# Software-pipeline reordering in the attention stage: TensorE runs the value product one trip later, ScalarE stores its output later within a trip

A Trainium2 kernel in raw Bass, reviewed for correctness before it was run.

## The reference

~~~python
import numpy as np
import jax
import jax.numpy as jnp
def _softmax(x, axis=-1):
    return jax.nn.softmax(x, axis=axis)
def _gelu(x):
    return jax.nn.gelu(x, approximate=True)
def _silu(x):
    return jax.nn.silu(x)
def _sigmoid(x):
    return jax.nn.sigmoid(x)
def _layernorm(x, axis=-1, eps=1e-05):
    m = jnp.mean(x, axis=axis, keepdims=True)
    v = jnp.var(x, axis=axis, keepdims=True)
    return (x - m) / jnp.sqrt(v + eps)
def _scatter_add(tgt, idx, src, axis=0):
    return tgt.at[idx].add(src)
def _segment_sum(src, seg, n):
    return jax.ops.segment_sum(src, seg, n)
kernel_name = 'mk_hybrid_d1_jaxref_r8_341682'
def setup_inputs(seed: int=0):
    np.random.seed(seed)
    _w = jnp.asarray
    def _L0_attn_a_setup():
        import jax, jax.numpy as jnp
        import numpy as np
        D_MODEL = 128
        D_STATE = 128
        D_CONV = 4
        EXPAND = 2
        HEADDIM = 128
        NGROUPS = 1
        CHUNK = 32
        D_INNER = EXPAND * D_MODEL
        NHEADS = D_INNER // HEADDIM
        D_IN_PROJ = 2 * D_INNER + 2 * NGROUPS * D_STATE + NHEADS
        CONV_DIM = D_INNER + 2 * NGROUPS * D_STATE
        DT_MIN, DT_MAX = (0.001, 0.02)
        EPS = 1e-05
        def _segsum(x):
            T = x.shape[-1]
            xc = jnp.cumsum(x, axis=-1)
            s = xc[..., :, None] - xc[..., None, :]
            mask = jnp.tril(jnp.ones((T, T), dtype=bool))
            return jnp.where(mask, s, -jnp.inf)
        def _mamba2_forward(u, W_in, conv_w, conv_b, dt_bias, A_log, D, norm_w, W_out):
            b, l, _ = u.shape
            h, p, n, cs, K = (NHEADS, HEADDIM, D_STATE, CHUNK, D_CONV)
            d_ssm = D_INNER
            zxbcdt = jnp.einsum('bld,ed->ble', u, W_in)
            z = zxbcdt[..., :d_ssm]
            xBC = zxbcdt[..., d_ssm:d_ssm + CONV_DIM]
            dt_raw = zxbcdt[..., d_ssm + CONV_DIM:]
            xp = jnp.pad(xBC, ((0, 0), (K - 1, 0), (0, 0)))
            xc = conv_b
            for k in range(K):
                xc = xc + xp[:, k:k + l, :] * conv_w[:, k]
            xc = jax.nn.silu(xc)
            x = xc[..., :d_ssm].reshape(b, l, h, p)
            Bmat = xc[..., d_ssm:d_ssm + n]
            Cmat = xc[..., d_ssm + n:]
            dt = jax.nn.softplus(dt_raw + dt_bias)
            A = -jnp.exp(A_log)
            dA = dt * A
            nc = l // cs
            xd = (x * dt[..., None]).reshape(b, nc, cs, h, p)
            Bn = Bmat.reshape(b, nc, cs, n)
            Cn = Cmat.reshape(b, nc, cs, n)
            Ac = jnp.moveaxis(dA.reshape(b, nc, cs, h), -1, 1)
            A_cs = jnp.cumsum(Ac, axis=-1)
            L = jnp.exp(_segsum(Ac))
            Y_diag = jnp.einsum('bcln,bcsn,bhcls,bcshp->bclhp', Cn, Bn, L, xd)
            decay_states = jnp.exp(A_cs[..., -1:] - A_cs)
            states = jnp.einsum('bcsn,bhcs,bcshp->bchpn', Bn, decay_states, xd)
            chunk_decay = jnp.exp(A_cs[..., -1])
            states_t = jnp.moveaxis(states, 1, 0)
            decay_t = jnp.moveaxis(chunk_decay, -1, 0)
            def step(carry, inp):
                s, d = inp
                new = carry * d[..., None, None] + s
                return (new, carry)
            _, prev_states = jax.lax.scan(step, jnp.zeros_like(states_t[0]), (states_t, decay_t))
            prev_states = jnp.moveaxis(prev_states, 0, 1)
            state_decay = jnp.exp(A_cs)
            Y_off = jnp.einsum('bcln,bchpn,bhcl->bclhp', Cn, prev_states, state_decay)
            Y = (Y_diag + Y_off).reshape(b, l, h, p) + x * D[None, None, :, None]
            y = Y.reshape(b, l, d_ssm)
            yg = y * jax.nn.silu(z)
            yg = yg * jax.lax.rsqrt(jnp.mean(yg * yg, axis=-1, keepdims=True) + EPS) * norm_w
            return jnp.einsum('bld,od->blo', yg, W_out)
        key = jax.random.key(seed)
        ks = jax.random.split(key, 8)
        u = jax.random.normal(ks[0], (4, 256, D_MODEL), dtype=jnp.float32)
        W_in = jax.random.normal(ks[1], (D_IN_PROJ, D_MODEL), dtype=jnp.float32) * D_MODEL ** (-0.5)
        conv_w = jax.random.normal(ks[2], (CONV_DIM, D_CONV), dtype=jnp.float32) * D_CONV ** (-0.5)
        conv_b = jnp.zeros((CONV_DIM,), dtype=jnp.float32)
        dt = jnp.exp(jax.random.uniform(ks[3], (NHEADS,)) * (np.log(DT_MAX) - np.log(DT_MIN)) + np.log(DT_MIN))
        dt_bias = dt + jnp.log(-jnp.expm1(-dt))
        A_log = jnp.log(jax.random.uniform(ks[4], (NHEADS,), minval=1.0, maxval=16.0))
        D = jnp.ones((NHEADS,), dtype=jnp.float32)
        norm_w = jnp.ones((D_INNER,), dtype=jnp.float32)
        W_out = jax.random.normal(ks[5], (D_MODEL, D_INNER), dtype=jnp.float32) * D_INNER ** (-0.5)
        return {'u': u, 'W_in': W_in, 'conv_w': conv_w, 'conv_b': conv_b, 'dt_bias': dt_bias, 'A_log': A_log, 'D': D, 'norm_w': norm_w, 'W_out': W_out}
    _L0_attn_a_in = _L0_attn_a_setup()
    def _L0_attn_b_setup():
        import jax, jax.numpy as jnp
        import numpy as np
        NUM_HEADS = 16
        D_MODEL = 128
        D_HEAD = D_MODEL // NUM_HEADS
        TOP_K = 64
        key = jax.random.key(seed)
        k0, k1, k2 = jax.random.split(key, 3)
        B, S = (2, 256)
        x = jax.random.normal(k0, (B, S, D_MODEL), dtype=jnp.float32)
        w_qkv_w = jax.random.normal(k1, (3 * D_MODEL, D_MODEL), dtype=jnp.float32) * (1.0 / np.sqrt(D_MODEL))
        w_qkv_b = jnp.zeros((3 * D_MODEL,), dtype=jnp.float32)
        w_out_w = jax.random.normal(k2, (D_MODEL, D_MODEL), dtype=jnp.float32) * (1.0 / np.sqrt(D_MODEL))
        w_out_b = jnp.zeros((D_MODEL,), dtype=jnp.float32)
        return {'x': x, 'w_qkv_w': w_qkv_w, 'w_qkv_b': w_qkv_b, 'w_out_w': w_out_w, 'w_out_b': w_out_b}
    _L0_attn_b_in = _L0_attn_b_setup()
    def _L0_ffn_setup():
        import jax, jax.numpy as jnp
        import numpy as np
        B, T, D = (2, 256, 128)
        E, K, FF = (8, 2, 512)
        def _reference_tuple_inner(x, gate_w, gate_b, w1, b1, w2, b2):
            n_experts = w1.shape[0]
            gate_logits = x @ gate_w + gate_b
            topk_vals, topk_idx = jax.lax.top_k(gate_logits, K)
            topk_w = jax.nn.softmax(topk_vals, axis=-1)
            onehot = jax.nn.one_hot(topk_idx, n_experts, dtype=x.dtype)
            comb = jnp.sum(onehot * topk_w[..., None], axis=2)
            h = jax.nn.gelu(jnp.einsum('btd,edf->ebtf', x, w1) + b1[:, None, None, :], approximate=False)
            y = jnp.einsum('ebtf,efd->ebtd', h, w2) + b2[:, None, None, :]
            output = jnp.einsum('ebtd,bte->btd', y, comb)
            expert_counts = jnp.sum(onehot, axis=(0, 1, 2)).astype(jnp.float32)
            return (output, gate_logits, topk_idx, expert_counts)
        key = jax.random.key(seed)
        ks = jax.random.split(key, 4)
        scale = 0.02
        return {'x': jax.random.normal(ks[0], (B, T, D), jnp.float32), 'gate_w': jax.random.normal(ks[1], (D, E), jnp.float32) * scale, 'gate_b': jnp.zeros((E,), jnp.float32), 'w1': jax.random.normal(ks[2], (E, D, FF), jnp.float32) * scale, 'b1': jnp.zeros((E, FF), jnp.float32), 'w2': jax.random.normal(ks[3], (E, FF, D), jnp.float32) * scale, 'b2': jnp.zeros((E, D), jnp.float32)}
    _L0_ffn_in = _L0_ffn_setup()
    _d = {'L0_attn_a_u': _L0_attn_a_in['u'], 'L0_attn_a_W_in': _L0_attn_a_in['W_in'], 'L0_attn_a_conv_w': _L0_attn_a_in['conv_w'], 'L0_attn_a_conv_b': _L0_attn_a_in['conv_b'], 'L0_attn_a_dt_bias': _L0_attn_a_in['dt_bias'], 'L0_attn_a_A_log': _L0_attn_a_in['A_log'], 'L0_attn_a_D': _L0_attn_a_in['D'], 'L0_attn_a_norm_w': _L0_attn_a_in['norm_w'], 'L0_attn_a_W_out': _L0_attn_a_in['W_out'], 'L0_attn_b_w_qkv_w': _L0_attn_b_in['w_qkv_w'], 'L0_attn_b_w_qkv_b': _L0_attn_b_in['w_qkv_b'], 'L0_attn_b_w_out_w': _L0_attn_b_in['w_out_w'], 'L0_attn_b_w_out_b': _L0_attn_b_in['w_out_b'], 'L0_ffn_gate_w': _L0_ffn_in['gate_w'], 'L0_ffn_gate_b': _L0_ffn_in['gate_b'], 'L0_ffn_w1': _L0_ffn_in['w1'], 'L0_ffn_b1': _L0_ffn_in['b1'], 'L0_ffn_w2': _L0_ffn_in['w2'], 'L0_ffn_b2': _L0_ffn_in['b2']}
    _x0 = _d['L0_attn_a_u']
    _d['L0_attn_a_u'] = jax.random.normal(jax.random.fold_in(jax.random.key(seed), 1), (1, 2048, 128), dtype=_x0.dtype)
    del _x0
    return _d
def reference(L0_attn_a_u, L0_attn_a_W_in, L0_attn_a_conv_w, L0_attn_a_conv_b, L0_attn_a_dt_bias, L0_attn_a_A_log, L0_attn_a_D, L0_attn_a_norm_w, L0_attn_a_W_out, L0_attn_b_w_qkv_w, L0_attn_b_w_qkv_b, L0_attn_b_w_out_w, L0_attn_b_w_out_b, L0_ffn_gate_w, L0_ffn_gate_b, L0_ffn_w1, L0_ffn_b1, L0_ffn_w2, L0_ffn_b2):
    def _L0_attn_a_ref(u, W_in, conv_w, conv_b, dt_bias, A_log, D, norm_w, W_out):
        import jax, jax.numpy as jnp
        import numpy as np
        D_MODEL = 128
        D_STATE = 128
        D_CONV = 4
        EXPAND = 2
        HEADDIM = 128
        NGROUPS = 1
        CHUNK = 32
        D_INNER = EXPAND * D_MODEL
        NHEADS = D_INNER // HEADDIM
        D_IN_PROJ = 2 * D_INNER + 2 * NGROUPS * D_STATE + NHEADS
        CONV_DIM = D_INNER + 2 * NGROUPS * D_STATE
        DT_MIN, DT_MAX = (0.001, 0.02)
        EPS = 1e-05
        def _segsum(x):
            T = x.shape[-1]
            xc = jnp.cumsum(x, axis=-1)
            s = xc[..., :, None] - xc[..., None, :]
            mask = jnp.tril(jnp.ones((T, T), dtype=bool))
            return jnp.where(mask, s, -jnp.inf)
        def _mamba2_forward(u, W_in, conv_w, conv_b, dt_bias, A_log, D, norm_w, W_out):
            b, l, _ = u.shape
            h, p, n, cs, K = (NHEADS, HEADDIM, D_STATE, CHUNK, D_CONV)
            d_ssm = D_INNER
            zxbcdt = jnp.einsum('bld,ed->ble', u, W_in)
            z = zxbcdt[..., :d_ssm]
            xBC = zxbcdt[..., d_ssm:d_ssm + CONV_DIM]
            dt_raw = zxbcdt[..., d_ssm + CONV_DIM:]
            xp = jnp.pad(xBC, ((0, 0), (K - 1, 0), (0, 0)))
            xc = conv_b
            for k in range(K):
                xc = xc + xp[:, k:k + l, :] * conv_w[:, k]
            xc = jax.nn.silu(xc)
            x = xc[..., :d_ssm].reshape(b, l, h, p)
            Bmat = xc[..., d_ssm:d_ssm + n]
            Cmat = xc[..., d_ssm + n:]
            dt = jax.nn.softplus(dt_raw + dt_bias)
            A = -jnp.exp(A_log)
            dA = dt * A
            nc = l // cs
            xd = (x * dt[..., None]).reshape(b, nc, cs, h, p)
            Bn = Bmat.reshape(b, nc, cs, n)
            Cn = Cmat.reshape(b, nc, cs, n)
            Ac = jnp.moveaxis(dA.reshape(b, nc, cs, h), -1, 1)
            A_cs = jnp.cumsum(Ac, axis=-1)
            L = jnp.exp(_segsum(Ac))
            Y_diag = jnp.einsum('bcln,bcsn,bhcls,bcshp->bclhp', Cn, Bn, L, xd)
            decay_states = jnp.exp(A_cs[..., -1:] - A_cs)
            states = jnp.einsum('bcsn,bhcs,bcshp->bchpn', Bn, decay_states, xd)
            chunk_decay = jnp.exp(A_cs[..., -1])
            states_t = jnp.moveaxis(states, 1, 0)
            decay_t = jnp.moveaxis(chunk_decay, -1, 0)
            def step(carry, inp):
                s, d = inp
                new = carry * d[..., None, None] + s
                return (new, carry)
            _, prev_states = jax.lax.scan(step, jnp.zeros_like(states_t[0]), (states_t, decay_t))
            prev_states = jnp.moveaxis(prev_states, 0, 1)
            state_decay = jnp.exp(A_cs)
            Y_off = jnp.einsum('bcln,bchpn,bhcl->bclhp', Cn, prev_states, state_decay)
            Y = (Y_diag + Y_off).reshape(b, l, h, p) + x * D[None, None, :, None]
            y = Y.reshape(b, l, d_ssm)
            yg = y * jax.nn.silu(z)
            yg = yg * jax.lax.rsqrt(jnp.mean(yg * yg, axis=-1, keepdims=True) + EPS) * norm_w
            return jnp.einsum('bld,od->blo', yg, W_out)
        return _mamba2_forward(u, W_in, conv_w, conv_b, dt_bias, A_log, D, norm_w, W_out)
    def _L0_attn_b_ref(x, w_qkv_w, w_qkv_b, w_out_w, w_out_b):
        import jax, jax.numpy as jnp
        import numpy as np
        NUM_HEADS = 16
        D_MODEL = 128
        D_HEAD = D_MODEL // NUM_HEADS
        TOP_K = 64
        B, S, _ = x.shape
        qkv = x @ w_qkv_w.T + w_qkv_b
        qkv = qkv.reshape(B, S, NUM_HEADS, 3, D_HEAD)
        qkv = qkv.transpose(0, 2, 1, 3, 4)
        q, k, v = (qkv[..., 0, :], qkv[..., 1, :], qkv[..., 2, :])
        scores = jnp.einsum('bhqd,bhkd->bhqk', q, k) / np.sqrt(D_HEAD)
        _, idx = jax.lax.top_k(scores, TOP_K)
        knn_mask = jnp.zeros(scores.shape, dtype=bool).at[jnp.arange(B)[:, None, None, None], jnp.arange(NUM_HEADS)[None, :, None, None], jnp.arange(S)[None, None, :, None], idx].set(True)
        logits = jnp.where(knn_mask, scores, -jnp.inf)
        attn_w = jax.nn.softmax(logits, axis=-1)
        attn = jnp.einsum('bhqk,bhkd->bhqd', attn_w, v)
        attn = attn.transpose(0, 2, 1, 3).reshape(B, S, D_MODEL)
        return x + attn @ w_out_w.T + w_out_b
    def _L0_ffn_ref(x, gate_w, gate_b, w1, b1, w2, b2):
        import jax, jax.numpy as jnp
        import numpy as np
        B, T, D = (2, 256, 128)
        E, K, FF = (8, 2, 512)
        def _reference_tuple_inner(x, gate_w, gate_b, w1, b1, w2, b2):
            n_experts = w1.shape[0]
            gate_logits = x @ gate_w + gate_b
            topk_vals, topk_idx = jax.lax.top_k(gate_logits, K)
            topk_w = jax.nn.softmax(topk_vals, axis=-1)
            onehot = jax.nn.one_hot(topk_idx, n_experts, dtype=x.dtype)
            comb = jnp.sum(onehot * topk_w[..., None], axis=2)
            h = jax.nn.gelu(jnp.einsum('btd,edf->ebtf', x, w1) + b1[:, None, None, :], approximate=False)
            y = jnp.einsum('ebtf,efd->ebtd', h, w2) + b2[:, None, None, :]
            output = jnp.einsum('ebtd,bte->btd', y, comb)
            expert_counts = jnp.sum(onehot, axis=(0, 1, 2)).astype(jnp.float32)
            return (output, gate_logits, topk_idx, expert_counts)
        return _reference_tuple_inner(x, gate_w, gate_b, w1, b1, w2, b2)[0]
    x = L0_attn_a_u
    x = x + _L0_attn_a_ref(_layernorm(x, axis=-1), L0_attn_a_W_in, L0_attn_a_conv_w, L0_attn_a_conv_b, L0_attn_a_dt_bias, L0_attn_a_A_log, L0_attn_a_D, L0_attn_a_norm_w, L0_attn_a_W_out)
    x = x + _L0_ffn_ref(_layernorm(x, axis=-1), L0_ffn_gate_w, L0_ffn_gate_b, L0_ffn_w1, L0_ffn_b1, L0_ffn_w2, L0_ffn_b2)
    x = x + _L0_attn_b_ref(_layernorm(x, axis=-1), L0_attn_b_w_qkv_w, L0_attn_b_w_qkv_b, L0_attn_b_w_out_w, L0_attn_b_w_out_b)
    x = x + _L0_ffn_ref(_layernorm(x, axis=-1), L0_ffn_gate_w, L0_ffn_gate_b, L0_ffn_w1, L0_ffn_b1, L0_ffn_w2, L0_ffn_b2)
    return x
_drawn_inputs = setup_inputs
def setup_inputs(seed=0):
    import zlib
    import numpy as np
    out = dict(_drawn_inputs(seed))
    spreads = {'L0_attn_a_conv_b': (0.0, 0.1),
     'L0_attn_a_D': (1.0, 0.2),
     'L0_attn_a_norm_w': (1.0, 0.2),
     'L0_attn_b_w_qkv_b': (0.0, 0.1),
     'L0_attn_b_w_out_b': (0.0, 0.1),
     'L0_ffn_gate_b': (0.0, 0.1),
     'L0_ffn_b1': (0.0, 0.416),
     'L0_ffn_b2': (0.0, 0.1)}
    factors = {}
    for name, (base, spread) in spreads.items():
        noise = np.random.default_rng([zlib.crc32(name.encode()), seed]).standard_normal(out[name].shape)
        drawn = base * np.exp(spread * noise) if base else spread * noise
        out[name] = jnp.asarray(drawn.astype(out[name].dtype))
    for name, factor in factors.items():
        out[name] = (out[name] * factor).astype(out[name].dtype)
    return out
~~~

## The kernel before

This version passed the check below.

Parts that the change does not touch are left out, as marked.

~~~python
from contextlib import ExitStack
import numpy as np
import concourse.bass as bass
from concourse import mybir
ALU = mybir.AluOpType
ACT = mybir.ActivationFunctionType
AX = mybir.AxisListType
F32 = mybir.dt.float32
BF16 = mybir.dt.bfloat16
P = 128
D = 128
BANK = 512
EPS = 1e-5
BIG = 1e30
HEADS, DH = 16, 8
class Chain:
    def __init__(self, eng, sem):
        self.eng, self.sem, self.n = eng, sem, 0
    def __call__(self, ins):
        self.n += 1
        ins.then_inc(self.sem, 1)
        self.eng.wait_ge(self.sem, self.n)
def constants(nc, ctx, S):
    sb = lambda name, shape: ctx.enter_context(nc.sbuf_tensor(name, shape, F32))
# ... lines 25 to 29 left out
    filled = ctx.enter_context(nc.semaphore("const_filled"))
    built = ctx.enter_context(nc.semaphore("const_built"))
# ... lines 32 to 54 left out
class Norm:
    def __init__(self, nc, ctx, tag, S):
        sem = lambda n: ctx.enter_context(nc.semaphore(f"{tag}_{n}"))
# ... lines 58 to 63 left out
    def vector(self, v, NT):
        S = self.S
# ... lines 66 to 87 left out
    def scalar(self, act, NT):
        S = self.S
# ... lines 90 to 94 left out
    def tensor(self, pe, NT):
        S = self.S
# ... lines 97 to 100 left out
def mamba(nc, ctx, S, A):
    with ExitStack() as own:
        sb = lambda name, shape: own.enter_context(nc.sbuf_tensor(name, shape, F32))
        sem = lambda name: ctx.enter_context(nc.semaphore("m_" + name))
        NT, T, H, G = S.NT, S.T, 2, 4
# ... lines 106 to 148 left out
        def _(pe):
# ... lines 150 to 173 left out
            def chunk(c, u):
# ... lines 175 to 186 left out
                for h in range(H):
                    Y = ps[:, 6 * BANK + h * P:6 * BANK + (h + 1) * P]
# ... lines 189 to 362 left out
def moe_semaphores(nc, ctx):
    sem = lambda n: ctx.enter_context(nc.semaphore("moe_" + n))
# ... lines 365 to 368 left out
def moe(nc, S, A, tag, s, norm, out=None):
    with ExitStack() as own:
        sb = lambda name, shape, dt=F32: own.enter_context(nc.sbuf_tensor(f"{tag}_{name}", shape, dt))
        NT, T, E, FB = S.NT, S.T, 8, 4
        NC = T // BANK
# ... lines 374 to 417 left out
        def _(pe):
# ... lines 419 to 430 left out
            def down(u, c, n):
                pe.wait_ge(s["hid_ready"], n + 1)
                for k in range(4):
                    Y = ps[:, (6 + c % 2) * BANK + k * P:(6 + c % 2) * BANK + (k + 1) * P]
# ... lines 435 to 447 left out
            hidden(0, 0, None)
            def expert(i, u, last=False):
                e = i * 2 + u
                pe.wait_ge(s[f"w2_loaded_{u}"], i * 16 + 16)
                for c in range(NC):
                    n = e * NC + c
                    if c < NC - 1:
                        hidden(u, c + 1, n + 1)
                    elif not last:
                        pe.wait_ge(s[f"w1_loaded_{1 - u}"], (i + u) * 16 + 16)
                        hidden(1 - u, 0, n + 1)
# ... lines 459 to 463 left out
            expert(E // 2 - 1, 0)
            expert(E // 2 - 1, 1, last=True)
        @block.scalar
        def _(act):
# ... lines 468 to 491 left out
        def _(v):
# ... lines 493 to 527 left out
            with v.Fori(0, E) as e:
                for c in range(NC):
# ... lines 530 to 532 left out
                    for k in range(4):
                        t = 4 * c + k
                        Y = ps[:, (6 + c % 2) * BANK + k * P:(6 + c % 2) * BANK + (k + 1) * P]
# ... lines 536 to 538 left out
TOPK = 64
PARTS = 3
SEGS = 16
ROUNDS = 7
LOWEST = -3.0e38
def attention(nc, ctx, S, A):
    with ExitStack() as own:
        NT, T = S.NT, S.T
        NCH = T // BANK
        sb = lambda name, shape, dt=F32: own.enter_context(nc.sbuf_tensor("at_" + name, shape, dt))
        sem = lambda name: ctx.enter_context(nc.semaphore("at_" + name))
        qT = sb("qT", [P, T])
        kT = sb("kT", [P, T])
        V = sb("V", [P, NT, HEADS, DH + 1])
        wo = sb("wo", [P, D])
        count = sb("count", [P, NT * HEADS])
        parts = nc.dram_tensor("qk_parts", (2, HEADS, PARTS, DH, T), BF16, kind="Internal").ap()
# ... lines 556 to 559 left out
def project_qkv(nc, ctx, S, A, qT, kT, V, wo, parts):
    with ExitStack() as own:
        NT, T = S.NT, S.T
        NCH = T // BANK
        sb = lambda name, shape, dt=F32: own.enter_context(nc.sbuf_tensor("qk_" + name, shape, dt))
# ... lines 565 to 572 left out
        s = {n: ctx.enter_context(nc.semaphore("qk_" + n)) for n in
# ... lines 574 to 625 left out
            nc.gpsimd.memset(V[:, :, :, DH:DH + 1], 1.0)
            pool.wait_ge(s["high_done"], 2)
            nc.gpsimd.tensor_tensor(left[:, 1, :], kT[:], part[:, 1, 0, :], ALU.subtract).then_inc(s["left_done_1"], 1)
            pool.wait_ge(s["mid_done"], 2)
            nc.gpsimd.tensor_tensor(part[:, 1, 2, :], left[:, 1, :], part[:, 1, 1, :],
                                    ALU.subtract).then_inc(s["low_done_1"], 1)
        @block.vector
        def _(v):
            norm.vector(v, NT)
            v.wait_ge(s["loaded"], 96)
            v.tensor_tensor(S.x[:], S.x[:], S.hn[:], ALU.add).then_inc(s["res"], 1)
            v.wait_ge(s["res"], 1)
            v.tensor_tensor(S.x[:], S.x[:], bo[:].unsqueeze(1).to_broadcast([P, NT, D]), ALU.add).then_inc(s["res"], 1)
            for n, (side, c) in enumerate(items):
                if c % 2 == 1:
                    v.wait_ge(s["ready_v"], n // NCH * 2 + c // 2 + 1)
                    v.tensor_scalar((qT, kT)[side][:, c * BANK:(c + 1) * BANK], ps[:, c * BANK:(c + 1) * BANK],
                                    bqk[:, side:side + 1], None,
                                    ALU.add).then_inc(s["stored_v"], 1)
            v.wait_ge(s["high_done"], 1)
            v.tensor_tensor(left[:, 0, :], qT[:], part[:, 0, 0, :], ALU.subtract).then_inc(s["left_done_0"], 1)
            for c in range(NCH):
                v.wait_ge(s["v_ready"], 4 * (c + 1))
                v.tensor_tensor(V[:, 4 * c:4 * c + 4, :, 0:DH],
                                ps[:, (4 + c) * BANK:(5 + c) * BANK].rearrange("p (t h d) -> p t h d", h=HEADS, d=DH),
                                bv[:].rearrange("p (h d) -> p h d", d=DH).unsqueeze(1).to_broadcast(
                                    [P, 4, HEADS, DH]), ALU.add).then_inc(s["v_stored"], 1)
            v.wait_ge(s["mid_done"], 1)
            v.tensor_tensor(part[:, 0, 2, :], left[:, 0, :], part[:, 0, 1, :], ALU.subtract).then_inc(
                s["low_done_0"], 1)
def ge(eng, sem, value):
    if not (isinstance(value, int) and value <= 0):
        eng.wait_ge(sem, value)
def select_and_mix(nc, ctx, S, parts, V, count):
    with ExitStack() as own:
        NT, T = S.NT, S.T
        NCH, NB = T // BANK, T // P
        SCALE = 1.0 / float(np.sqrt(DH))
        HALF = NT // 4
        BODY = NT // 2
        ROWS = PARTS * PARTS * DH
        N = NT * HEADS
        SEG = T // SEGS
        sb = lambda name, shape, dt=F32: own.enter_context(nc.sbuf_tensor("sm_" + name, shape, dt))
        qh = sb("qh", [ROWS, 2, T], BF16)
        kh = sb("kh", [ROWS, 2, T], BF16)
        sc = sb("sc", [P, 4, T])
        ex = sb("ex", [P, 4, T])
        side = sb("side", [P, 2, T], mybir.dt.bfloat16)
        drop = sb("drop", [P, 2, T], BF16)
        low = sb("low", [P, 2, T])
        pr = sb("pr", [P, 2, T])
        pT = sb("pT", [P, 2, T])
        cand = sb("cand", [P, 2, SEGS * 8])
        tops = sb("tops", [P, 2, ROUNDS, 8])
        nmax = sb("nmax", [P, 4, 1])
        rank = sb("rank", [P, 2, 1])
        nextT = sb("nextT", [P, 2, 8])
        pick = sb("pick", [P, 2, 8])
        kth = sb("kth", [P, 2, 1])
        vh = sb("vh", [P, 2, NB, DH + 1])
        outT = sb("outT", [DH + 1, P])
        rden = sb("rden", [P, 2, 1])
        above = sb("above", [P, 4, 1])
        iota8 = sb("iota8", [P, 8])
        attn = S.hT
        names = ("head_loaded head_ready s_ready sc_stored seg_done max_ready exp_done pivot_ready side_done low_done chain "
                 "rank_done next_done kth_done dropped kept turned pt_stored pt_stored_v v_ready mixed out_stored out_turned rden_done attn_done gate iota").split()
        s = {n: ctx.enter_context(nc.semaphore("sm_" + n)) for n in names}
        ps = S.ps
        block = own.enter_context(nc.Block())
        def tile(it, j):
            return it * BODY + j, (it % 2) * BODY + j, it // 2
        def at(start, size):
            return slice(start, start + size) if isinstance(start, int) else bass.ds(start, size)
        def run(eng, step, first=0, last=0):
            for j in range(BODY):
                step(0, j)
            with eng.Fori(1, N // BODY - 1) as it:
                for j in range(BODY):
                    step(it, j)
            for j in range(BODY):
                step(N // BODY - 1, j)
        def before(it, j, k):
            if j >= k:
                return it, j - k
            if isinstance(it, int) and it == 0:
                return None
            return it - 1, j - k + BODY
        def after(it, j, k):
            if j + k < BODY:
                return it, j + k
            if isinstance(it, int) and it == N // BODY - 1:
                return None
            return it + 1, j + k - BODY
        @block.sync
        def _(sp):
            def load(h, slot):
                for a in range(PARTS):
                    r = slice(a * PARTS * DH, (a + 1) * PARTS * DH)
                    qa = parts[0, at(h, 1), a, :, :].to_broadcast([PARTS, DH, T])
                    kb = parts[1, at(h, 1), :, :, :].rearrange("o b d t -> (o b d) t")
                    sp.dma_start(qh[r, at(slot, 1), :], qa).then_inc(s["head_loaded"], 16)
                    sp.dma_start(kh[r, at(slot, 1), :], kb).then_inc(s["head_loaded"], 16)
            load(0, 0)
            sp.wait_ge(s["head_loaded"], 16 * 2 * PARTS)
            sp.sem_inc(s["head_ready"], 1)
            load(1, 1)
            sp.wait_ge(s["head_loaded"], 2 * 16 * 2 * PARTS)
            sp.sem_inc(s["head_ready"], 1)
            with sp.Fori(1, HEADS // 2) as i:
                for u in range(2):
                    h = i * 2 + u
                    sp.wait_ge(s["s_ready"], (i * 2 - 1 + u) * NT)
                    load(h, u)
                    sp.wait_ge(s["head_loaded"], (h + 1) * 16 * 2 * PARTS)
                    sp.sem_inc(s["head_ready"], 1)
        @block.gpsimd
        def _(pool):
            nc.gpsimd.iota(iota8[:], pattern=[[1, 8]], base=0, channel_multiplier=0,
                           allow_small_or_imprecise_dtypes=True).then_inc(s["iota"], 1)
            def below(it, j):
                n = tile(it, j)[0]
                pool.wait_ge(s["side_done"], n + 1)
                pool.wait_ge(s["exp_done"], n + 1)
                ge(pool, s["next_done"], n - 1)
                nc.gpsimd.tensor_tensor(low[:, j % 2, :], ex[:, j % 4, :], side[:, j % 2, :],
                                        ALU.mult).then_inc(s["low_done"], 1)
            def keep(it, j):
                n = tile(it, j)[0]
                pool.wait_ge(s["dropped"], n + 1)
                ge(pool, s["turned"], (n - 1) * NCH)
                nc.gpsimd.tensor_tensor(pr[:, j % 2, :], ex[:, j % 4, :], drop[:, j % 2, :],
                                        ALU.mult).then_inc(s["kept"], 1)
            def copy_v(it, half):
                n, _, h = tile(it, half * HALF)
                ge(pool, s["mixed"], n - HALF if isinstance(n, int) and n < BODY else n - BODY + HALF)
                pool.sem_inc(s["gate"], 1)
                nc.gpsimd.tensor_copy(vh[:, half, :, :], V[:].rearrange("p t h d -> p t (h d)")[:, :, at(h * (DH + 1), DH + 1)]).then_inc(
                    s["v_ready"], 1)
            def step(it, j):
                if j % HALF == 1:
                    copy_v(it, j // HALF)
                below(it, j)
                old = before(it, j, 1)
                if old:
                    keep(*old)
            run(pool, step)
            keep(N // BODY - 1, BODY - 1)
        @block.tensor
        def _(pe):
            qf = qh[:].rearrange("r u t -> r (u t)")
            kf = kh[:].rearrange("r u t -> r (u t)")
            vf = V[:].rearrange("p t h d -> p t (h d)")
            def scores(it, j):
                n, qt, h = tile(it, j)
                if j == 0:
                    pe.wait_ge(s["head_ready"], h + 1)
                ge(pe, s["sc_stored"], n)
                for c in range(NCH):
                    ins = pe.matmul(ps[:, c * BANK:(c + 1) * BANK], qf[:, at((h % 2) * T + qt * P, P)],
                                    kf[:, at((h % 2) * T + c * BANK, BANK)], start=True, stop=True)
                ins.then_inc(s["s_ready"], 1)
            def turn(it, j, groups):
                n = tile(it, j)[0]
                pe.wait_ge(s["kept"], n + 1)
                for b in groups:
                    if b == 0:
                        ge(pe, s["pt_stored"], n * (NCH - 1))
                    elif b == 1:
                        ge(pe, s["pt_stored_v"], n)
                    else:
                        pe.wait_ge(s["pt_stored"], n * (NCH - 1) + b - 1)
                    for k in range(4):
                        kb = b * 4 + k
                        ins = pe.transpose(ps[:, (4 + b % 2) * BANK + k * P:(4 + b % 2) * BANK + (k + 1) * P],
                                           pr[:, j % 2, kb * P:(kb + 1) * P], S.ident[:])
                    ins.then_inc(s["turned"], 1)
            def mix(it, j):
                n = tile(it, j)[0]
                if j % HALF == 0:
                    pe.wait_ge(s["v_ready"], it * (BODY // HALF) + j // HALF + 1)
                pe.wait_ge(s["pt_stored"], n * (NCH - 1) + NCH - 1)
                pe.wait_ge(s["pt_stored_v"], n + 1)
                ge(pe, s["out_stored"], n)
                for kb in range(NB):
                    ins = pe.matmul(ps[0:DH + 1, 6 * BANK:6 * BANK + P], vh[:, j // HALF, kb, :],
                                    pT[:, j % 2, kb * P:(kb + 1) * P], start=(kb == 0), stop=(kb == NB - 1))
                ins.then_inc(s["mixed"], 1)
            def turn_back(it, j):
                n = tile(it, j)[0]
                pe.wait_ge(s["out_stored"], n + 1)
                ge(pe, s["attn_done"], n)
                pe.sem_inc(s["gate"], 1)
                pe.transpose(ps[:, 7 * BANK:7 * BANK + DH + 1], outT[:], S.ident[0:DH + 1, 0:DH + 1]).then_inc(
                    s["out_turned"], 1)
            EARLY, LATE = range(NCH // 2), range(NCH // 2, NCH)
            scores(0, 0)
            scores(0, 1)
            def step(it, j):
                nxt, new, old, out = after(it, j, 2), before(it, j, 3), before(it, j, 4), before(it, j, 6)
                if old:
                    turn(*old, LATE)
                if nxt:
                    scores(*nxt)
                if out:
                    turn_back(*out)
                if new:
                    turn(*new, EARLY)
                if old:
                    mix(*old)
            run(pe, step)
            last = N // BODY - 1
            turn_back(last, BODY - 6)
            for j in range(BODY - 4, BODY):
                turn(last, j, LATE)
                if j + 1 < BODY:
                    turn(last, j + 1, EARLY)
                turn_back(last, j - 1)
                mix(last, j)
            turn_back(last, BODY - 1)
        @block.scalar
        def _(act):
            def copy_scores(it, j):
                n = tile(it, j)[0]
                act.wait_ge(s["s_ready"], n + 1)
                ge(act, s["side_done"], n - 3)
                act.copy(sc[:, j % 4, :], ps[:, 0:T]).then_inc(s["sc_stored"], 1)
            def exps(it, j):
                n = tile(it, j)[0]
                act.wait_ge(s["max_ready"], n + 1)
                ge(act, s["kept"], n - 3)
                act.activation(ex[:, j % 4, :], sc[:, j % 4, :], ACT.Exp, scale=SCALE,
                               bias=nmax[:, j % 4, :]).then_inc(s["exp_done"], 1)
            def signs(it, j):
                n = tile(it, j)[0]
                act.wait_ge(s["pivot_ready"], n + 1)
                ge(act, s["low_done"], n - 1)
                act.activation(side[:, j % 2, :], sc[:, j % 4, :], ACT.Sign, scale=-1.0,
                               bias=tops[:, j % 2, ROUNDS - 1, 7:8],
                               accum_out=above[:, j % 4, :]).then_inc(s["side_done"], 1)
            def signs_kept(it, j):
                n = tile(it, j)[0]
                act.wait_ge(s["kth_done"], n + 1)
                ge(act, s["kept"], n - 1)
                ge(act, s["dropped"], n)
                act.sem_inc(s["gate"], 1)
                act.activation(drop[:, j % 2, :], ex[:, j % 4, :], ACT.Sign, scale=-(1.0 + 2.0 ** -23),
                               bias=kth[:, j % 2, :], accum_out=count[:, at(n, 1)]).then_inc(s["dropped"], 1)
            def move_turned(it, j, groups):
                n = tile(it, j)[0]
                ge(act, s["mixed"], n - 1)
                for b in groups:
                    act.wait_ge(s["turned"], n * NCH + b + 1)
                    act.activation(pT[:, j % 2, b * BANK:(b + 1) * BANK],
                                   ps[:, (4 + b % 2) * BANK:(5 + b % 2) * BANK], ACT.Relu,
                                   scale=-1.0).then_inc(s["pt_stored"], 1)
            def store_out(it, j):
                n = tile(it, j)[0]
                act.wait_ge(s["mixed"], n + 1)
                ge(act, s["out_turned"], n)
                act.copy(outT[:], ps[0:DH + 1, 6 * BANK:6 * BANK + P]).then_inc(s["out_stored"], 1)
            copy_scores(0, 0)
            copy_scores(0, 1)
            def step(it, j):
                nxt, old = after(it, j, 2), before(it, j, 3)
                exps(it, j)
                out = before(it, j, 5)
                if out:
                    store_out(*out)
                if old:
                    move_turned(*old, range(1))
                if nxt:
                    copy_scores(*nxt)
                if old:
                    move_turned(*old, range(1, NCH - 1))
                signs(it, j)
                old = before(it, j, 1)
                if old:
                    signs_kept(*old)
            run(act, step)
            last = N // BODY - 1
            signs_kept(last, BODY - 1)
            for j in (BODY - 3, BODY - 2, BODY - 1):
                store_out(last, j - 2)
                move_turned(last, j, range(NCH - 1))
            store_out(last, BODY - 2)
            store_out(last, BODY - 1)
        @block.vector
        def _(v):
            def seg_max(j, k):
                return v.max(cand[:, j % 2, k * 8:(k + 1) * 8], sc[:, j % 4, k:T:SEGS])
            def select(it, j):
                n = tile(it, j)[0]
                nxt = after(it, j, 1)
                if nxt:
                    v.wait_ge(s["sc_stored"], n + 2)
                    v.sem_inc(s["gate"], 1)
                c, todo = cand[:, j % 2, :], list(range(SEGS)) if nxt else []
                base = 2 * ROUNDS * j
                for r in range(ROUNDS):
                    top = tops[:, j % 2, r, :]
                    v.max(top, c).then_inc(s["chain"], 1)
                    if todo:
                        ins = seg_max(nxt[1], todo.pop(0))
                    v.wait_ge(s["chain"], base + 2 * r + 1)
                    if r == 0:
                        v.tensor_scalar(nmax[:, j % 4, :], tops[:, j % 2, 0, 0:1], -SCALE, None,
                                        ALU.mult).then_inc(s["max_ready"], 1)
                    if r < ROUNDS - 1:
                        v.match_replace(c, top, c, LOWEST).then_inc(s["chain"], 1)
                    else:
                        v.sem_inc(s["chain"], 1)
                        v.sem_inc(s["pivot_ready"], 1)
                    if todo:
                        ins = seg_max(nxt[1], todo.pop(0))
                    if r < ROUNDS - 1:
                        v.wait_ge(s["chain"], base + 2 * r + 2)
                while todo:
                    ins = seg_max(nxt[1], todo.pop(0))
                if nxt:
                    ins.then_inc(s["seg_done"], 1)
            def find(it, j, old):
                n = tile(it, j)[0]
                if old:
                    invert(*old)
                v.wait_ge(s["side_done"], n + 1)
                v.tensor_scalar(rank[:, j % 2, :], above[:, j % 4, :], 0.5, TOPK - 1 - (T + 1) / 2.0, ALU.mult,
                                ALU.add).then_inc(s["rank_done"], 1)
                v.wait_ge(s["low_done"], n + 1)
                v.sem_inc(s["gate"], 1)
                v.max(nextT[:, j % 2, :], low[:, j % 2, :]).then_inc(s["next_done"], 1)
                if old:
                    output(*old)
                v.wait_ge(s["next_done"], n + 1)
                v.scalar_tensor_tensor(pick[:, j % 2, :], iota8[:], rank[:, j % 2, :], nextT[:, j % 2, :],
                                       ALU.is_equal, ALU.mult, accum_out=kth[:, j % 2, :]).then_inc(s["kth_done"], 1)
            def invert(it, j):
                n = tile(it, j)[0]
                v.wait_ge(s["out_turned"], n + 1)
                v.reciprocal(rden[:, j % 2, :], ps[:, 7 * BANK + DH:7 * BANK + DH + 1]).then_inc(
                    s["rden_done"], 1)
            def output(it, j):
                n, qt, h = tile(it, j)
                v.wait_ge(s["rden_done"], n + 1)
                v.sem_inc(s["gate"], 1)
                v.tensor_scalar(attn[:, at(qt * D + h * DH, DH)], ps[:, 7 * BANK:7 * BANK + DH],
                                rden[:, j % 2, :], None, ALU.mult).then_inc(s["attn_done"], 1)
            def move_last(it, j):
                n = tile(it, j)[0]
                v.wait_ge(s["turned"], n * NCH + NCH)
                ge(v, s["mixed"], n - 1)
                v.tensor_scalar(pT[:, j % 2, (NCH - 1) * BANK:], ps[:, 5 * BANK:6 * BANK], -1.0, 0.0, ALU.mult,
                                ALU.max).then_inc(s["pt_stored_v"], 1)
            v.wait_ge(s["iota"], 1)
            v.wait_ge(s["sc_stored"], 1)
            for k in range(SEGS):
                ins = seg_max(0, k)
            ins.then_inc(s["seg_done"], 1)
            def step(it, j):
                if j == 0 :
                    v.sem_clear(s["chain"])
                n = tile(it, j)[0]
                v.wait_ge(s["seg_done"], n + 1)
                v.sem_inc(s["gate"], 1)
                select(it, j)
                old = before(it, j, 1)
                if old:
                    find(*old, before(it, j, 6))
                old = before(it, j, 3)
                if old:
                    move_last(*old)
            run(v, step)
            last = N // BODY - 1
            find(last, BODY - 1, (last, BODY - 6))
            invert(last, BODY - 5)
            output(last, BODY - 5)
            for j in (BODY - 3, BODY - 2, BODY - 1):
                move_last(last, j)
                invert(last, j - 1)
                output(last, j - 1)
            invert(last, BODY - 1)
            output(last, BODY - 1)
def redo(nc, ctx, S, qT, kT, V, count):
    with ExitStack() as own:
        NT, T = S.NT, S.T
        NCH, NB = T // BANK, T // P
        N = NT * HEADS
        HALVES = N // P
        SCALE = 1.0 / float(np.sqrt(DH))
        I32 = mybir.dt.int32
        sb = lambda name, shape, dt=F32: own.enter_context(nc.sbuf_tensor("re_" + name, shape, dt))
        bad = sb("bad", [P, N])
        flag = sb("flag", [P, HALVES])
        row = sb("row", [1, 2, N])
        per = sb("per", [1, HEADS])
        flag_i = sb("flag_i", [1, N], I32)
        order_i = sb("order_i", [1, N], I32)
        per_i = sb("per_i", [1, HEADS], I32)
        qs = sb("qs", [P, P])
        sc = sb("sc", [P, T])
        rest = sb("rest", [P, T])
        ex = sb("ex", [P, T])
        pr = sb("pr", [P, T])
        pT = sb("pT", [P, T])
        tops = sb("tops", [P, TOPK // 8, 8])
        nmax = sb("nmax", [P, 1])
        den = sb("den", [P, 1])
        rden = sb("rden", [P, 1])
        names = ("bad_done flag_sum flag_done rows_ready rows_done ints_done redone qs_ready s_ready sc_stored chain "
                 "max_ready exp_done kept turned pt_stored mixed rden_done gate").split()
        s = {n: ctx.enter_context(nc.semaphore("re_" + n)) for n in names}
        ps = S.ps
        block = own.enter_context(nc.Block())
        def each_flagged(eng, body):
            eng.wait_ge(s["ints_done"], 4)
            with eng.Fori(0, HEADS) as h:
                with eng.If(eng.value_load(per_i[0:1, bass.ds(h, 1)], min_val=0, max_val=NT) > 0):
                    with eng.Fori(0, NT) as qt:
                        n = h * NT + qt
                        with eng.If(eng.value_load(flag_i[0:1, bass.ds(n, 1)], min_val=0, max_val=1) > 0):
                            k = eng.value_load(order_i[0:1, bass.ds(n, 1)], min_val=0, max_val=N - 1)
                            eng.wait_ge(s["redone"], k + 1)
                            eng.sem_inc(s["gate"], 1)
                            body(qt, h, k)
        @block.gpsimd
        def _(pool):
            def body(qt, h, k):
                nc.gpsimd.tensor_tensor(qs[:], qT[:, bass.ds(qt * P, P)],
                                        S.headmask[:, bass.ds(h, 1)].to_broadcast([P, P]),
                                        ALU.mult).then_inc(s["qs_ready"], 1)
            each_flagged(pool, body)
        @block.tensor
        def _(pe):
            vf = V[:].rearrange("p t h d -> p t (h d)")
            pe.wait_ge(s["bad_done"], 1)
            for i in range(HALVES):
                ins = pe.matmul(ps[:, i:i + 1], bad[:, i * P:(i + 1) * P], S.ones[:, 0:1], start=True, stop=True)
            ins.then_inc(s["flag_sum"], 1)
            pe.wait_ge(s["flag_done"], 1)
            for i in range(HALVES):
                pe.matmul(ps[0:1, BANK + i * P:BANK + (i + 1) * P], flag[:, i:i + 1], S.ident[:], start=True, stop=True)
                for k in range(i + 1):
                    ins = pe.matmul(ps[0:1, 2 * BANK + i * P:2 * BANK + (i + 1) * P], flag[:, k:k + 1],
                                    S.upper[:] if k == i else S.ones[:], start=(k == 0), stop=(k == i))
            ins.then_inc(s["rows_ready"], 1)
            def body(qt, h, k):
                pe.wait_ge(s["qs_ready"], k + 1)
                for c in range(NCH):
                    ins = pe.matmul(ps[:, c * BANK:(c + 1) * BANK], qs[:], kT[:, c * BANK:(c + 1) * BANK],
                                    start=True, stop=True)
                ins.then_inc(s["s_ready"], 1)
                pe.wait_ge(s["kept"], k + 1)
                for b in range(NB):
                    ins = pe.transpose(ps[:, b * P:(b + 1) * P], pr[:, b * P:(b + 1) * P], S.ident[:])
                ins.then_inc(s["turned"], 1)
                pe.wait_ge(s["pt_stored"], k + 1)
                for b in range(NB):
                    ins = pe.matmul(ps[:, 6 * BANK:6 * BANK + DH], pT[:, b * P:(b + 1) * P],
                                    vf[:, b, bass.ds(h * (DH + 1), DH)], start=(b == 0), stop=(b == NB - 1))
                ins.then_inc(s["mixed"], 1)
            each_flagged(pe, body)
        @block.scalar
        def _(act):
            def body(qt, h, k):
                act.wait_ge(s["s_ready"], k + 1)
                act.copy(sc[:], ps[:, 0:T]).then_inc(s["sc_stored"], 1)
                act.wait_ge(s["max_ready"], k + 1)
                act.activation(ex[:], sc[:], ACT.Exp, scale=SCALE, bias=nmax[:]).then_inc(s["exp_done"], 1)
                act.wait_ge(s["turned"], k + 1)
                act.copy(pT[:], ps[:, 0:T]).then_inc(s["pt_stored"], 1)
            each_flagged(act, body)
        @block.vector
        def _(v):
            v.tensor_scalar(bad[:], count[:], float(T - 2 * TOPK), None, ALU.not_equal).then_inc(s["bad_done"], 1)
            v.wait_ge(s["flag_sum"], 1)
            v.tensor_scalar(flag[:], ps[:, 0:HALVES], 1.0, None, ALU.min).then_inc(s["flag_done"], 1)
# ... lines 1103 to 1134 left out
def project_out(nc, ctx, S, A, wo):
    with ExitStack() as own:
        NT, T = S.NT, S.T
        s = {n: ctx.enter_context(nc.semaphore("po_" + n)) for n in "turned stored ready added".split()}
        aT = own.enter_context(nc.sbuf_tensor("po_aT", [P, T], F32))
# ... lines 1140 to 1165 left out
def program(nc, ins, out, stages):
    S, A = Shared(), ins
    S.T = A["u"].shape[0]
    S.NT = S.T // P
    with ExitStack() as ctx:
        sb = lambda name, shape: ctx.enter_context(nc.sbuf_tensor(name, shape, F32))
# ... lines 1172 to 1176 left out
        S.ps = ctx.enter_context(nc.psum_tensor("ps", [P, 8 * BANK], F32))
        S.x_loaded = ctx.enter_context(nc.semaphore("x_loaded"))
        S.m_loaded = ctx.enter_context(nc.semaphore("m_loaded"))
# ... lines 1180 to 1197 left out
def write_out(nc, ctx, S, out):
    stored = ctx.enter_context(nc.semaphore("stored"))
# ... lines 1200 to 1204 left out
def kernel(**inputs):
# ... lines 1206 to 1238 left out
    aps = {k: nc.dram_tensor(f"in_{k}", a.shape, _mybir.dt.from_np(a.dtype), kind="ExternalInput").ap()
           for k, a in arrays.items()}
    out = nc.dram_tensor("out_x", (u.shape[1], D), _mybir.dt.float32, kind="ExternalOutput").ap()
# ... lines 1242 to 1244 left out
STAGES = 4
~~~

## The change

The change loosens the per-trip coupling between TensorE and ScalarE in `select_and_mix`. The value product `mix` moves from the end of the trip that finishes a tile's transposes to the start of the next trip, so TensorE need not wait at once for the last `pT` pieces. ScalarE's `store_out` moves behind the `pT` evacuations and the score copy, so those are issued sooner. The epilogue gains one `mix` to account for the extra trip of delay.

~~~diff
--- before.py
+++ after.py
@@ -822,21 +822,23 @@
             EARLY, LATE = range(NCH // 2), range(NCH // 2, NCH)
             scores(0, 0)
             scores(0, 1)
             def step(it, j):
-                nxt, new, old, out = after(it, j, 2), before(it, j, 3), before(it, j, 4), before(it, j, 6)
+                nxt, new, old = after(it, j, 2), before(it, j, 3), before(it, j, 4)
+                whole, out = before(it, j, 5), before(it, j, 6)
+                if whole:
+                    mix(*whole)
                 if old:
                     turn(*old, LATE)
                 if nxt:
                     scores(*nxt)
                 if out:
                     turn_back(*out)
                 if new:
                     turn(*new, EARLY)
-                if old:
-                    mix(*old)
             run(pe, step)
             last = N // BODY - 1
+            mix(last, BODY - 5)
             turn_back(last, BODY - 6)
             for j in range(BODY - 4, BODY):
                 turn(last, j, LATE)
                 if j + 1 < BODY:
@@ -889,17 +891,17 @@
             copy_scores(0, 1)
             def step(it, j):
                 nxt, old = after(it, j, 2), before(it, j, 3)
                 exps(it, j)
-                out = before(it, j, 5)
-                if out:
-                    store_out(*out)
                 if old:
                     move_turned(*old, range(1))
                 if nxt:
                     copy_scores(*nxt)
                 if old:
                     move_turned(*old, range(1, NCH - 1))
+                out = before(it, j, 5)
+                if out:
+                    store_out(*out)
                 signs(it, j)
                 old = before(it, j, 1)
                 if old:
                     signs_kept(*old)
~~~

## The check

The check is the build for the chip, then a run in the instruction-level simulator with its race detector on. The run must end, and the outputs must be finite and agree with the reference within bounds. The ways it can end:

A. it passes
B. a data race: two accesses to the same memory (SBUF, PSUM or DRAM) that nothing orders, a PSUM bank conflict among them
C. a semaphore race: a wait that different increments can meet, or an increment or clear that is not ordered with a wait and can change what the wait sees
D. deadlock or hang: instructions wait on each other for ever, whether the build finds the cycle, the simulator stops, or the run times out
E. NaN or inf turns up in an output or on the way
F. wrong values: finite, but they differ from the reference by more than the check allows
G. a read of memory that was never written or still holds another tile's data, or an access out of bounds
H. the build refuses the kernel: no space, an operand or instruction that the hardware rules do not allow, or a check of the builder such as low-precision accumulation
I. the chip stops the program with an error

## The review, before the run

Sizes: T = 2048, so NT = 16, NCH = 4, BODY = 8, HALF = 4 and N = 256. `run` makes 32 passes of 8 steps. Tiles and steps are numbered flat below; pass 0 is straight-line Python, so its numbers are exact.

**Highest risk: TensorE and ScalarE order around `out_stored` and `turned`.** Both queues are in order, so each wait blocks everything behind it.

TensorE at step s now issues `mix(s-5)`, `turn(s-4, LATE)`, `scores(s+2)`, `turn_back(s-6)`, `turn(s-3, EARLY)`. ScalarE at step s now issues `exps(s)`, `move_turned(s-3, [0])`, `copy_scores(s+2)`, `move_turned(s-3, [1, 2])`, `store_out(s-5)`, `signs(s)`, `signs_kept(s-1)`.

Two waits matter:
- `mix(n)` keeps `ge(pe, s["out_stored"], n)`, so it needs `store_out(n-1)`.
- `move_turned(n, b)` keeps `act.wait_ge(s["turned"], n * NCH + b + 1)`. For b = 2 this is a LATE group, which TensorE issues only at its step n+4.

Tracing pass 0:
- TensorE step 3: `turn(0, EARLY)`, `turned` = 2.
- Step 4: no mix yet. `turn(0, LATE)` gives 4 and `turn(1, EARLY)` gives 6.
- Step 5: `mix(0)`. Its `out_stored` bound is 0, so `ge` emits nothing. `pt_stored` >= 3 comes from ScalarE step 3, and `pt_stored_v` >= 1 from `move_last(0)` on VectorE. It runs. Then `turn(1, LATE)` gives 8 and `turn(2, EARLY)` gives 10.
- Step 6 begins with `mix(1)`, which waits for `out_stored` >= 1. Only `store_out(0)` can provide that. `turn(2, LATE)`, which would raise `turned` to 11, stands behind it.
- ScalarE step 5: `exps(5)`, `move_turned(2, [0])` at `turned` >= 9, `copy_scores(7)`, then group 1 at 10; all are met. Group 2 waits for `turned` >= 11. `store_out(0)` stands behind it.

TensorE holds the eleventh `turned` behind `out_stored` >= 1, and ScalarE holds the first `out_stored` behind `turned` >= 11. No other instruction increments either semaphore, so the cycle closes at step 6 of the first pass. In general, `mix(n-1)` at TensorE step n+4 needs `store_out(n-2)`, which sits after `move_turned(n, 2)` in ScalarE step n+3, and that needs `turn(n, LATE)` after the same `mix`.

In the old order `store_out` preceded `move_turned`, and `turn(..., LATE)` opened the TensorE step. Either half of the old order breaks this cycle; the two moves together close it.

**Other places checked:**
- PSUM banks 4 and 5: the waits inside `turn` are unchanged and still order each group against the evacuation of the previous occupant. Safe.
- PSUM bank 6: `mix` waits on `out_stored` and `store_out` on `mixed` >= n+1. No overlap; the fault is progress, not ordering.
- `outT` and bank 7: `store_out` still waits on `out_turned`, and `turn_back` on `out_stored` and `attn_done`. Safe.
- `pT` slots: `move_turned` and `move_last` wait on `mixed` >= n-1, which covers the tile two back even with the later `mix`.
- `vh` slots: `copy_v` waits on `mixed`, whose counting is unchanged.
- `mix` count: the last `step` issues tile BODY-6, the added line issues BODY-5 and the loop issues the last four. Each tile is mixed once, in order.
- Shapes, dtypes, numerics and allocations are untouched, so a refused build, NaN or wrong values have no new source. Every access up to the stall is ordered as before.

The least trustworthy place is the pair `mix(*whole)` at the head of the TensorE step and `store_out(*out)` after `move_turned(*old, range(1, NCH - 1))`.

Chances: A 2%, B 1%, C 1%, D 94%, E 0.5%, F 0.5%, G 0.5%, H 0.5%, I 0%.

Forecast: D.

## The result

The version deadlocked.

~~~text
DeadlockException: Deadlock detected!
simulate(): machine quiescent with 42 timeline(s) still parked — deadlock:
  core 0 I-2504: parked on SemWait { wait: SyncWait { sync_type: semaphore, id: 210, ant_name: Some("sm_side_done"), wait_mode: sem_ge_imm, wait_value: Some(6), wait_reg: None }, receive_overhead_ns: 8 }
  core 0 I-2828: parked on DeviceAcquire { device: Engine { engine: PE, component: WAIT_STAGE }, role: OTHER, parts: DeviceParts { mask: 65535, mode: 0 } }
  core 0 I-2828: parked on SemWait { wait: SyncWait { sync_type: semaphore, id: 223, ant_name: Some("sm_out_stored"), wait_mode: sem_ge_imm, wait_value: Some(1), wait_reg: None }, receive_overhead_ns: 29 }
  core 0 I-2829: parked on DeviceAcquire { device: Engine { engine: PE, component: WAIT_STAGE }, role: OTHER, parts: DeviceParts { mask: 65535, mode: 0 } }
  core 0 I-2830: parked on DeviceAcquire { device: Engine { engine: PE, component: WAIT_STAGE }, role: OTHER, parts: DeviceParts { mask: 65535, mode: 0 } }
  core 0 I-2831: parked on DeviceAcquire { device: Engine { engine: PE, component: WAIT_STAGE }, role: OTHER, parts: DeviceParts { mask: 65535, mode: 0 } }
  core 0 I-2832: parked on DeviceAcquire { device: Engine { engine: PE, component: WAIT_STAGE }, role: OTHER, parts: DeviceParts { mask: 65535, mode: 0 } }
  core 0 I-2833: parked on DeviceAcquire { device: Engine { engine: PE, component: WAIT_STAGE }, role: OTHER, parts: DeviceParts { mask: 65535, mode: 0 } }
  core 0 I-2834: parked on DeviceAcquire { device: Engine { engine: PE, component: WAIT_STAGE }, role: OTHER, parts: DeviceParts { mask: 65535, mode: 0 } }
  core 0 I-2835: parked on DeviceAcquire { device: Engine { engine: PE, component: WAIT_STAGE }, role: OTHER, parts: DeviceParts { mask: 65535, mode: 0 } }
  core 0 I-2836: parked on DeviceAcquire { device: Engine { engine: PE, component: ISSUE_QUEUE }, role: OTHER, parts: DeviceParts { mask: 65535, mode: 0 } }
  core 0 I-4269: parked on SemWait { wait: SyncWait { sync_type: semaphore, id: 218, ant_name: Some("sm_turned"), wait_mode: sem_ge_imm, wait_value: Some(11), wait_reg: None }, receive_overhead_ns: 8 }
  core 0 I-4271: parked on DeviceAcquire { device: Engine { engine: Activation, component: WAIT_STAGE }, role: OTHER, parts: DeviceParts { mask: 65535, mode: 0 } }
  core 0 I-4273: parked on DeviceAcquire { device: Engine { engine: Activation, component: WAIT_STAGE }, role: OTHER, parts: DeviceParts { mask: 65535, mode: 0 } }
[cut]
~~~

## The repair

A later version passed the same check. Against the failing version:

~~~diff
--- before.py
+++ after.py
@@ -890,23 +890,23 @@
             copy_scores(0, 0)
             copy_scores(0, 1)
             def step(it, j):
                 nxt, old = after(it, j, 2), before(it, j, 3)
                 exps(it, j)
                 if old:
                     move_turned(*old, range(1))
                 if nxt:
                     copy_scores(*nxt)
-                if old:
-                    move_turned(*old, range(1, NCH - 1))
                 out = before(it, j, 5)
                 if out:
                     store_out(*out)
+                if old:
+                    move_turned(*old, range(1, NCH - 1))
                 signs(it, j)
                 old = before(it, j, 1)
                 if old:
                     signs_kept(*old)
             run(act, step)
             last = N // BODY - 1
             signs_kept(last, BODY - 1)
             for j in (BODY - 3, BODY - 2, BODY - 1):
                 store_out(last, j - 2)
~~~

## Which parts matter

Each of these was run through the same check:

- only the part of the repair at lines 899 to 900 (from `if old:`) of the failing version: deadlocked, as before
- only the part of the repair at lines 904 to 904 (from `signs(it, j)`) of the failing version: failed with a data race ("RaceCondition: Single-core race (core 0) / WRITE(sm_pT) without proper synchronization with prior op WRITE(sm_pT) which is Activation instruction #289, but this WRITE is only synchronized with Activation instructions through #287. / Prior Instruction I-4225 : ACT Activation wait:S[sm_turned]>=2 out=[dt.float32@sm_pT_set+512:[[4096, 128], [1, 512]]] in=[dt.float32@ps_set+2560:[[4096, 128], [1, 512]], 0, -1, 0] func=ActivationFunctionType.Relu  update:S[sm_pt_stored]++1")

## Why

The fault is the place of `store_out(*out)` in ScalarE's `step`. The change put it behind `move_turned(*old, range(1, NCH - 1))`.

**Code order at the stall.** The first pass of `run` is straight-line Python, so trips can be counted there.

TensorE, trip j = 6, in order:
- `mix(*whole)`, tile 1. It carries `ge(pe, s["out_stored"], n)`, a wait for 1.
- `turn(*old, LATE)`, tile 2. Its first group raises `turned` from 10 to 11.

ScalarE, trip j = 5, in order:
- `move_turned(*old, range(1))` for tile 2, then `copy_scores` for tile 7.
- `move_turned(*old, range(1, NCH - 1))` for tile 2. Group b = 2 waits for 2 * 4 + 2 + 1 = 11 on `turned`.
- `store_out(*out)` for tile 0, the first increment of `out_stored`.
- `signs` for tile 5.

So TensorE waits on `out_stored` for an increment that stands behind ScalarE's wait. ScalarE waits on `turned` for an increment that stands behind TensorE's wait. Nothing else raises either semaphore.

**The message.** It prints `sm_out_stored` with `wait_value: Some(1)` and `sm_turned` with `wait_value: Some(11)`. `turn_back` of tile 0 would also wait for 1, but it comes after `turn` of tile 2 in TensorE's order. With `turned` still short of 11, the parked wait is that of `mix`. The wait for `sm_side_done` at 6 is a consequence: `signs` of tile 5 stands behind `store_out`. Both `below` and `find` of tile 5 wait for that value. The printed line does not say which one is parked.

**The repair.** It swaps the two calls. `store_out` of tile 0 now waits on `mix` of tile 0, which opens TensorE's trip j = 5 and emits no `out_stored` wait. The TensorE work that group 0 and `copy_scores`, still ahead of it, wait for is issued in that trip too. `out_stored` reaches 1, `mix` of tile 1 runs, and `turn` of tile 2 then supplies the eleventh `turned`. In general, `mix(n-1)` needs `store_out(n-2)`, which no longer waits on `turn(n, LATE)`. The cycle is gone, so this is a cure, and no wait was dropped. The repair keeps `store_out` behind group 0 and `copy_scores`, so those positions did no harm. It also keeps the whole TensorE move, so `mix` at the head of the trip is not wrong in itself.

**The parts.** Both parts of the repair belong to one move.
- Removing the call at lines 899 to 900 alone leaves groups 1 and 2 unevacuated during the loop. It deadlocked. Its message is not printed, but the code gives a different cycle. `turn` of tile 0, group 3, waits for `pt_stored` >= 2. The next such increment is group 0 of tile 1, which needs `turned` >= 5, while `turned` stands at 3.
- Adding the call before line 904 alone evacuates those groups twice. The race on `sm_pT` is the second write of the same slot by the same engine. It arises in trip j = 3, before the cycle could close. That run therefore says nothing about the deadlock itself.

**Not settled.** No run reverts the TensorE move alone. By the code that would still stall. The old `mix` of tile 1, at the end of trip j = 5, also waits for `out_stored` >= 1, and `turn` of tile 2, LATE, comes only in trip j = 6 (not run).

## On a chip

Yes, it would hang: the cycle lies in the program's own semaphore waits and the order of each queue. The Trainium skill's PSUM page states that ScalarE's queue is strict FIFO and that TensorE's matmuls start and complete in program order, and its "Debugging Trainium Hangs" page names unsatisfiable semaphore waits as a usual cause of kernel hangs. No chip run is shown.

## The review in hindsight

The review forecast D and named the exact pair of waits. The deciding step was the trip-by-trip trace of pass 0: "TensorE holds the eleventh `turned` behind `out_stored` >= 1, and ScalarE holds the first `out_stored` behind `turned` >= 11." The message prints both values.

One claim was too broad: "Either half of the old order breaks this cycle; the two moves together close it." The ScalarE half holds, as the repair shows. The TensorE half was not traced. With the old TensorE order, `mix(*old)` of tile 1 ends trip j = 5 and already waits for `out_stored` >= 1, while `turn(*old, LATE)` of tile 2 opens trip j = 6. ScalarE would still hold `store_out` behind `turned` >= 11, so by the code the ScalarE move closes the cycle without the TensorE move (not run). Tracing the reverted TensorE trip in the same way would have shown it, and would have narrowed the blame to one line instead of two.

## What to carry to other kernels

When a change reorders calls inside an in-order engine's trip, list for each moved call the waits that now stand in front of it, and find which engine and which trip supplies each one. Here a producer's increment was put behind a wait that only the next trip of its own consumer could meet. Write out the first trips with real semaphore values, past the point where every pipeline stage has begun and the waits that are skipped for the first tile have become real. Here the first `mix` emits no `out_stored` wait, and the stall comes at the second, in trip j = 6. When two engines are reordered at once, trace each move alone as well, so that the repair falls on the one that closes the cycle.
